# A change to a kernel

A Trainium2 kernel in Tile. Each change is traced through the code before it is run; then its result is given, and at the end why.

## The inputs

From the reference program:

~~~python
kernel_name = 'mk_adj_preln_d4_adj_128_24b017'
~~~

The reference program's inputs, by name, type and shape:

~~~text
x: float32 [2708, 128]
adj: float32 [2708, 2708]
L0_gnn_W1: float32 [128, 128]
L0_gnn_b1: float32 [128]
L0_gnn_W2: float32 [128, 128]
L0_gnn_b2: float32 [128]
L1_gnn_W: float32 [128, 128]
L1_gnn_a: float32 [1, 256]
L2_gnn_W_self: float32 [128, 128]
L2_gnn_W_neigh: float32 [128, 128]
L3_gnn_kernel: float32 [128, 128]
L3_gnn_bias: float32 [128]
~~~

## The kernel

This version passes the check below. Parts that the changes do not touch are left out, as marked.

~~~python
from contextlib import ExitStack
import concourse.bass as bass
import concourse.tile as tile
from concourse import mybir
from concourse.masks import make_identity
from concourse._compat import with_exitstack
F32 = mybir.dt.float32
U32 = mybir.dt.uint32
BF16 = mybir.dt.bfloat16
AF = mybir.ActivationFunctionType
ALU = mybir.AluOpType
AX = mybir.AxisListType
PSUM = bass.MemoryType.PSUM
DRAM = bass.MemoryType.DRAM
P = 128
TOPK = 4
PER = P - 2
BIG = float(2**23)
@with_exitstack
def kernel_body(
    ctx: ExitStack,
    tc: tile.TileContext,
# ... lines 23 to 35 left out
):
    nc = tc.nc
    N, D = x.shape
    assert D == P
    T = -(-N // P)
    TAIL = N - (T - 1) * P
    KBS = [(k0, min(512, N - k0)) for k0 in range(0, N, 512)]
    NKB = len(KBS)
    GROUPS = [(t, min(t + 4, T)) for t in range(0, T, 4)]
    L0_RES = 5
    TAIL_RES = 6
    def width(t):
        return TAIL if t == T - 1 else P
    def cols(t):
        return slice(t * P, t * P + width(t))
    consts = ctx.enter_context(tc.tile_pool(name="consts", bufs=1))
    keep = ctx.enter_context(tc.tile_pool(name="keep", bufs=1))
    small = ctx.enter_context(tc.tile_pool(name="small", bufs=2))
    lay = ctx.enter_context(tc.tile_pool(name="lay", bufs=1))
    big = ctx.enter_context(tc.tile_pool(name="big", bufs=4))
    dram = ctx.enter_context(tc.tile_pool(name="dram", bufs=1, space=DRAM))
    ps_s = ctx.enter_context(tc.tile_pool(name="ps_s", bufs=2, space=PSUM))
    ps_a = ctx.enter_context(tc.tile_pool(name="ps_a", bufs=1, space=PSUM))
    def pin(ins):
        return tc.keep_in_program_order(ins)
    resident = {}
    pools = {}
    def chunk(i):
        if i in resident:
            return resident[i]
        if i >= T - pools["n"]:
            c = resident[i] = pools["res"].tile([P, N + 1], F32, name=f"res{i}")
        else:
            c = big.tile([P, N + 1], F32, name="chunk", tag="big")
        pin(nc.sync.dma_start(c[: width(i), :N], adjT[i * P : i * P + width(i), :]))
        if i == T - 1:
            pools["apart"] = True
        return c
    def last_rows():
        pools["apart"] = False
        for g in range(1, 4):
            pin(
                nc.sync.dma_start(
                    resident[T - 1][32 * g : 32 * g + TAIL, :N], adjT[(T - 1) * P :, :]
                )
            )
    def spread(y, queue):
        for g in range(1, 4):
            queue.dma_start(y[32 * g : 32 * g + TAIL, T - 1, :], y[:TAIL, T - 1, :])
    rows_open = ExitStack()
    res_rows = rows_open.enter_context(tc.tile_pool(name="rows", bufs=1))
    pools.update(res=res_rows, n=L0_RES)
    xs = keep.tile([P, T, D], F32, name="xs")
    nc.vector.memset(xs[:, T - 1, :], 0.0)
    pin(nc.sync.dma_start(xs[:, : T - 1, :], x[: (T - 1) * P, :].rearrange("(t p) f -> p t f", p=P)))
    FIRST = 4
    for i in range(FIRST):
        resident[i] = chunk(i)
        if i == 0:
            pin(nc.sync.dma_start(xs[:TAIL, T - 1, :], x[(T - 1) * P :, :]))
    ident = consts.tile([P, P], F32, name="ident")
    make_identity(nc, ident)
    ones = consts.tile([P, P], F32, name="ones")
    nc.vector.memset(ones, 1.0)
    ln_eps = consts.tile([P, 1], F32, name="ln_eps")
    nc.vector.memset(ln_eps, 1e-5)
    d2_eps = consts.tile([P, 1], F32, name="d2_eps")
    nc.vector.memset(d2_eps, 1e-10)
    def load_w(name, w):
        t = consts.tile([P, P], F32, name=name)
        nc.gpsimd.dma_start(t, w)
        return t
    def load_b(name, b):
        t = consts.tile([P, P], F32, name=name)
        nc.gpsimd.dma_start(t, bass.AP(tensor=b.tensor, offset=b.offset, ap=[[0, P], [1, P]]))
        return t
# ... lines 112 to 116 left out
    a_nat = consts.tile([P, 2], F32, name="a_nat")
# ... lines 118 to 121 left out
    ident_b = consts.tile([P, P], BF16, name="ident_b")
    nc.vector.tensor_copy(ident_b, ident)
    ones_b = consts.tile([P, P], BF16, name="ones_b")
    nc.vector.memset(ones_b, 1.0)
    node_id = consts.tile([P, T], F32, name="node_id")
    nc.gpsimd.iota(node_id, [[P, T]], base=0, channel_multiplier=1, allow_small_or_imprecise_dtypes=True)
    behind = consts.tile([P, T], F32, name="behind")
    nc.gpsimd.iota(behind[:, : T - 1], [[-P, T - 1]], base=N - P, channel_multiplier=0, allow_small_or_imprecise_dtypes=True)
    nc.vector.memset(behind[:, T - 1 :], 0.0)
    starts = consts.tile([P, T - 1], F32, name="starts")
    nc.gpsimd.iota(starts, [[PER, T - 1]], base=PER, channel_multiplier=0, allow_small_or_imprecise_dtypes=True)
    forty = consts.tile([P, 1], F32, name="forty")
    nc.vector.memset(forty, 40.0)
    zero = consts.tile([P, 2 * T], F32, name="zero")
    nc.vector.memset(zero, 0.0)
    tri = consts.tile([P, P], BF16, name="tri")
# ... lines 138 to 142 left out
    from_2 = consts.tile([P, P], F32, name="from_2")
    nc.gpsimd.iota(from_2, [[1, P]], base=-2, channel_multiplier=0, allow_small_or_imprecise_dtypes=True)
    tiles = consts.tile([P, T], F32, name="tiles")
    nc.gpsimd.iota(tiles, [[1, T]], base=0, channel_multiplier=0, allow_small_or_imprecise_dtypes=True)
    no_id = consts.tile([P, T], F32, name="no_id")
    no_r = consts.tile([P, T], F32, name="no_r")
    for v, base, fill in ((no_id, N - 1, 1e6), (no_r, N + 1, -1e5)):
        nc.gpsimd.affine_select(
            out=v, in_=zero[:, :T], pattern=[[-PER, T]], compare_op=ALU.is_ge, fill=fill, base=base, channel_multiplier=-1
        )
    nc.vector.memset(no_r[:2, :], -1e5)
    LAST = -(-(N - (T - 1) * PER + 3) // 16) * 16
    HALF = KBS[NKB // 2][0]
    table = dram.tile([P * (T - 1) + LAST, N + 1], F32, name="table")
    turn = [0]
    def evacuate(dst, src):
        turn[0] ^= 1
        if turn[0]:
            nc.vector.tensor_copy(dst, src)
        else:
            nc.scalar.copy(dst, src)
    def acc(b):
        return ps_a.tile([P, 512], F32, name=f"acc{b}")
    def warm(p, n):
        for _ in range(n):
            pin(
                nc.tensor.matmul(
                    p, ident_b, ident_b[:, None, :].to_broadcast([P, 4, P]), start=True, stop=True
                )
            )
    def span(g):
        return slice(GROUPS[g][0] * P, min(GROUPS[g][1] * P, N))
    def layernorm_relu(dst, g):
        t0, t1 = GROUPS[g]
        n = t1 - t0
        st = small.tile([P, 4, 6], F32, name="ln_st")
        mv = small.tile([P, 4, 2], F32, name="ln_mv")
        rs = small.tile([P, 4], F32, name="ln_rs")
        for t in range(t0, t1):
            nc.vector.bn_stats(st[:, t - t0, :], xs[:, t, :])
            nc.vector.bn_aggr(mv[:, t - t0, :], st[:, t - t0, :])
        root = nc.scalar.activation(rs[:, :n], mv[:, :n, 1], AF.Sqrt, bias=ln_eps)
        nc.vector.reciprocal(rs[:, :n], rs[:, :n])
        nm = small.tile([P, 4], F32, name="ln_nm")
        nc.vector.scalar_tensor_tensor(
            nm[:, :n], mv[:, :n, 0], -1.0, rs[:, :n], op0=ALU.mult, op1=ALU.mult
        )
        for t in range(t0, t1):
            o = t - t0
            nc.scalar.activation(
                dst[:, t, :],
                xs[:, t, :],
                AF.Relu,
                scale=rs[:, o : o + 1],
                bias=nm[:, o : o + 1],
            )
        return root
    def scale_nodes(dst, src, v, t0, t1):
        nc.vector.tensor_tensor(
            dst[:, t0:t1, :],
            src[:, t0:t1, :],
            v[:, t0:t1, None].to_broadcast([P, t1 - t0, D]),
            ALU.mult,
        )
    def inv_sqrt(name, v):
        r = small.tile([P, T], F32, name=name + "_s")
        nc.scalar.activation(r, v, AF.Sqrt)
        d = keep.tile([P, T], F32, name=name)
        nc.vector.reciprocal(d, r)
        return d
    def transposed(dst, src, g, copy=evacuate):
        t0, t1 = GROUPS[g]
        p = ps_s.tile([P, 512], F32, name="ps")
        for t in range(t0, t1):
            o = (t - t0) * P
            nc.tensor.transpose(
                p[:, o : o + width(t)], src[: width(t), t, :], ident[: width(t), : width(t)]
            )
        copy(dst[:, span(g)], p[:, : span(g).stop - span(g).start])
    def node_product(srcT, w, g, use, behind=False):
        t0, t1 = GROUPS[g]
        p = ps_s.tile([P, 4, P], F32, name="ps")
        for t in range(t0, t1):
            if w is None:
                nc.tensor.transpose(p[: width(t), t - t0, :], srcT[:, cols(t)], ident)
            else:
                mm = nc.tensor.matmul(
                    p[: width(t), t - t0, :], srcT[:, cols(t)], w, start=True, stop=True
                )
                if behind and t == t0:
                    pin(mm)
        for t in range(t0, t1):
            use(t, p[: width(t), t - t0, :])
    def aggregate(y, done, more=None, kept=0, back=1, first=1):
        out = [acc(b) for b in range(NKB)]
        last = T - pools["n"]
        def product(i, b):
            k0, n = KBS[b]
            r = slice(32 * (b % 4), 32 * (b % 4) + TAIL) if i == T - 1 else slice(0, P)
            nc.tensor.matmul(
                out[b][:, :n],
                y[r, i, :],
                chunk(i)[r, k0 : k0 + n],
                start=(i == 0),
                stop=(i == T - 2),
            )
        for i in range(last):
            if more is not None:
                more(i)
            resident[i] = chunk(i)
            if i > 2 and T - 1 in resident and pools["apart"]:
                last_rows()
            for b in range(NKB):
                product(i, b)
            if i < last - kept:
                del resident[i]
            if i >= back and (i - back) % 2 == 0:
                absent = [j for j in range(last, T) if j not in resident]
                for j in absent[: first if i == back else 1]:
                    chunk(j)
        if more is not None:
            for i in range(last, T):
                more(i)
        for b in range(NKB):
            product(T - 1, b)
        for b in range(NKB):
            for i in range(last, T - 1):
                product(i, b)
            if b:
                done(b - 1, out)
        done(NKB - 1, out)
    NG = len(GROUPS)
    degs = keep.tile([P, T], F32, name="degs")
    nc.vector.memset(degs, 1.0)
    l0 = ExitStack()
    res = l0.enter_context(tc.tile_pool(name="l0_res", bufs=1))
    sums = [ps_s.tile([P, 512], F32, name="ps") for _ in range(2)]
    h0 = lay.tile([P, T, D], F32, name="h0", tag="Z")
    h0T = lay.tile([P, N], F32, name="h0T", tag="T")
    y1 = lay.tile([P, T, D], F32, name="y1", tag="Y")
    hw2 = lay.tile([P, T, D], F32, name="hw2", tag="H")
    nc.vector.memset(y1[:, T - 1, :], 0.0)
    nc.vector.memset(hw2[:, T - 1, :], 0.0)
    def weighted(g, part):
        t0, t1 = GROUPS[g]
        if part == 0:
            p = acc(g % 2)
            for t in range(t0, t1):
                o = (t - t0) * P
                mm = nc.tensor.transpose(
                    p[:, o : o + width(t)], h0[: width(t), t, :], ident[: width(t), : width(t)]
                )
                if t == t0:
                    pin(mm)
            nc.scalar.copy(h0T[:, span(g)], p[:, : span(g).stop - span(g).start])
            return
        dst, w = ((y1, w1), (hw2, w2))[part - 1]
        p = acc(2 * part + g % 2)
        for t in range(t0, t1):
            o = (t - t0) * P
            mm = nc.tensor.matmul(
                p[: width(t), o : o + P], h0T[:, cols(t)], w, start=True, stop=True
            )
            if t == t0:
                pin(mm)
        for a, e, n in ((t0, min(t1, T - 1), P), (max(t0, T - 1), t1, TAIL)):
            if a < e:
                (nc.scalar.copy, nc.vector.tensor_copy)[part - 1](
                    dst[:n, a:e, :],
                    p[:n, (a - t0) * P : (e - t0) * P].rearrange("p (t f) -> p t f", f=P),
                )
    for g in range(NG):
        layernorm_relu(h0, g)
    for n_, i in enumerate([*range(T - 2), T - 1, T - 2]):
        c = chunk(i)
        w = width(i)
        if 3 <= n_ < 3 + 3 * NG:
            weighted((n_ - 3) // 3, (n_ - 3) % 3)
        for b, (k0, n) in enumerate(KBS):
            g = 32 * (b % 4)
            nc.tensor.matmul(
                sums[b // 4][g : g + 32, :n],
                ones[:w, :32],
# ... lines 326 to 329 left out
        if i < FIRST:
            del resident[i]
        if n_ >= T - 6:
            warm(acc(0), 3)
    sum_rows = lay.tile([P, 1024], F32, name="sum_rows", tag="U")
    for half, p0, p1 in ((0, 0, 128), (1, 0, 32 * (NKB - 5)), (1, 32 * (NKB - 5), 32 * (NKB - 4))):
        n = KBS[4 * half + p0 // 32][1]
        evacuate(sum_rows[p0:p1, 512 * half : 512 * half + n], sums[half][p0:p1, :n])
    for g0, g1 in [(0, 4)] + [(b, b + 1) for b in range(4, NKB)]:
        pd = acc(max(g0 - 3, 0))
        r0, r1 = 32 * (g0 % 4), 32 * (g0 % 4 + g1 - g0)
# ... lines 341 to 357 left out
    for t0, t1 in GROUPS:
        scale_nodes(y1, y1, dinv, t0, t1)
    spread(y1, nc.gpsimd)
    uT = lay.tile([P, N], F32, name="u1T", tag="U")
    z = lay.tile([P, T, D], F32, name="z", tag="Z")
    zT = lay.tile([P, N], F32, name="zT", tag="T")
    sq = keep.tile([P, T, 1], F32, name="sq")
    parts = [res.tile([P, 4, 4, 32], BF16, name=f"parts{i}") for i in range(2)]
    for v in parts:
        nc.vector.memset(v, 0.0)
    rest = res.tile([P, T, 2], F32, name="rest")
    sq_rows = res.tile([P, N], BF16, name="sq_rows")
    nc.vector.memset(z[:, T - 1, :], 0.0)
    def make_z(t, p):
        w = width(t)
        nc.vector.scalar_tensor_tensor(
            z[:w, t, :], p, dinv[:w, t : t + 1], b1[:w, :], op0=ALU.mult, op1=ALU.add
        )
    def to_z(g, s1):
        t0, t1 = GROUPS[g]
        k0, n = KBS[g]
# ... lines 379 to 382 left out
        for t in range(t0, t1):
            junk = small.tile([P, D], F32, name="junk")
# ... lines 385 to 390 left out
        def four(v):
            return v.to_broadcast([P, n, 4])
# ... lines 393 to 399 left out
        p = ps_s.tile([P, 512], F32, name="ps")
# ... lines 401 to 412 left out
    wgT = consts.tile([P, P], F32, name="wgT")
    wga = consts.tile([P, 2], F32, name="wga")
    rep = consts.tile([P, P], F32, name="rep")
    wrow = consts.tile([P, P], F32, name="wrow")
    p = ps_s.tile([P, 512], F32, name="ps")
    pin(nc.tensor.transpose(p[:, :P], wg, ident))
    nc.vector.tensor_copy(wgT, p[:, :P])
    p = ps_s.tile([P, 512], F32, name="ps")
    nc.tensor.matmul(p[:, :2], wgT, a_nat, start=True, stop=True)
    nc.vector.tensor_copy(wga, p[:, :2])
    nc.vector.tensor_scalar(rep, ones, wga[:, 1:2], None, op0=ALU.mult)
    nc.tensor.matmul(
        p[:, P : 2 * P], wga[:, 1:2].to_broadcast([P, P]), ident, start=True, stop=True
    )
    nc.vector.tensor_copy(wrow, p[:, P : 2 * P])
    top_v = res.tile([P, T, 8], F32, name="top_v")
    top_i = res.tile([P, T, 8], U32, name="top_i")
    LATE = T - 5
    strips = []
    nc.vector.memset(top_v[:, T - 1, :], 0.0)
    def strip(t):
        if t == LATE:
            i = T - L0_RES
            del resident[i]
            return res_rows.tile([P, N + 1], F32, name=f"strip{t}", tag=f"res{i}")[:, :N]
        if LATE < t < LATE + 3:
            return lay.tile([P, N], F32, name=f"strip{t}", tag="UZ"[t - LATE - 1])
        return big.tile([P, N + 1], F32, name="strip", tag="big")[:, :N]
    for t in range(T):
        w = width(t)
        s = strip(t)
        zz = [acc(b) for b in range(NKB)]
        for bs in (range(4), range(4, NKB)):
            for b in bs:
                k0, n = KBS[b]
                mm = nc.tensor.matmul(
                    zz[b][:w, :n], zT[:, cols(t)], zT[:, k0 : k0 + n], start=True, stop=False
                )
                if t == 1 and b == 0:
                    pin(mm)
            for b in bs:
                k0, n = KBS[b]
                g = 32 * (b % 4)
                nc.tensor.matmul(
                    zz[b][:w, :n],
                    ones_b[g : g + 3, :w],
                    sq_rows[g : g + 3, k0 : k0 + n],
                    start=False,
                    stop=True,
                )
                copied = nc.scalar.copy(s[:w, k0 : k0 + n], zz[b][:w, :n])
        strips.append(s)
        nc.vector.max(top_v[:w, t, :], s[:w, :])
        if t < LATE:
            nc.vector.max_index(top_i[:w, t, :], top_v[:w, t, :], s[:w, :])
# ... lines 468 to 470 left out
    near_u = res.tile([P, T, TOPK], U32, name="near_u")
    near_t = small.tile([P, T, TOPK], U32, name="near_t")
    def row_numbers(w, t0, t1):
        i, q, u = (v[:w, t0:t1, :TOPK] for v in (top_i, near_t, near_u))
        nc.vector.tensor_scalar(q, i, 7, None, op0=ALU.logical_shift_right)
        nc.vector.tensor_scalar(u, i, 127, None, op0=ALU.bitwise_and)
        nc.vector.scalar_tensor_tensor(u, u, float(T), q, op0=ALU.mult, op1=ALU.add)
    def find_last(t):
        w = width(t)
        pin(nc.vector.max_index(top_i[:w, t, :], top_v[:w, t, :], strips[t][:w, :]))
    sim = res.tile([P, T, TOPK], F32, name="sim")
    pin(
        nc.vector.scalar_tensor_tensor(
            sim, top_v[:, :, :TOPK], -2.0, sq.to_broadcast([P, T, TOPK]), op0=ALU.mult, op1=ALU.add
        )
    )
    pin(nc.vector.tensor_scalar(sim, sim, 0.0, None, op0=ALU.max))
    nc.scalar.activation(sim, sim, AF.Ln, bias=d2_eps)
    nc.scalar.activation(sim, sim, AF.Exp, scale=0.5)
    nc.scalar.activation(sim, sim, AF.Exp, scale=-0.5)
    row_numbers(P, 0, LATE)
    deg2 = small.tile([P, T, 1], F32, name="deg2")
    pin(nc.vector.tensor_reduce(deg2, sim, AX.X, ALU.add))
    deg2s = small.tile([P, T], F32, name="deg2s")
    pin(nc.vector.tensor_tensor(deg2s, deg2[:, :, 0], degs, ALU.add))
    dinv2 = keep.tile([P, T], F32, name="dinv2")
    nc.scalar.activation(deg2s, deg2s, AF.Ln)
    nc.scalar.activation(dinv2, deg2s, AF.Exp, scale=-0.5)
    warm(acc(5), 16)
    y2 = lay.tile([P, T, D], F32, name="y2", tag="Y")
    ydr = dram.tile([P * T, D], F32, name="ydr")
    for i in range(2):
        resident[i] = chunk(i)
    for t0, t1 in ((0, 9), (9, 17), (17, T)):
        for t in range(t0, t1):
            if t % 5 in (1, 3):
                scaled = nc.scalar.mul(y2[:, t, :], hw2[:, t, :], dinv2[:, t : t + 1])
            else:
                nc.vector.tensor_scalar(
                    y2[:, t, :], hw2[:, t, :], dinv2[:, t : t + 1], None, op0=ALU.mult
                )
        pin(
            nc.sync.dma_start(
                ydr.rearrange("(p t) f -> p t f", t=T)[:, t0:t1, :], y2[:, t0:t1, :]
            )
        )
# ... lines 517 to 520 left out
    row_numbers(P, LATE, T - 1)
    row_numbers(TAIL, T - 1, T)
    simd = res.tile([P, T, TOPK], F32, name="simd")
    nc.vector.tensor_tensor(
        simd, sim, dinv2[:, :, None].to_broadcast([P, T, TOPK]), ALU.mult
    )
    near_p = res.tile([P, 1], U32, name="near_p")
    simd_p = res.tile([P, 1], F32, name="simd_p")
    nc.vector.memset(near_p, 0)
    nc.vector.memset(simd_p, 0.0)
    for k in range(TOPK):
        for dst, src in ((near_p, near_u), (simd_p, simd)):
            nc.scalar.dma_start(dst[32 * k : 32 * k + TAIL, :], src[:TAIL, T - 1, k : k + 1])
    four_w = res.tile([P, 32], F32, name="four_w")
    nc.vector.tensor_tensor(four_w, ident[:, 0:32], ident[:, 32:64], ALU.add)
    nc.vector.tensor_tensor(four_w, four_w, ident[:, 64:96], ALU.add)
    nc.vector.tensor_tensor(four_w, four_w, ident[:, 96:128], ALU.add)
    def gathered(idx):
        g = res.tile([P, D], F32, name="gath", bufs=23)
        nc.gpsimd.indirect_dma_start(
            out=g[: idx.shape[0], :],
            out_offset=None,
            in_=ydr[:, :],
            in_offset=bass.IndirectOffsetOnAxis(ap=idx, axis=0),
        )
        return g
    def add_near(t, late=False):
        if t == T - 1:
            g = gathered(near_p)
            nc.vector.tensor_scalar(four_w, four_w, simd_p, None, op0=ALU.mult)
            p = ps_s.tile([P, 512], F32, name="ps")
            nc.tensor.matmul(p[:TAIL, :P], four_w[:, :TAIL], g, start=True, stop=True)
            nc.vector.tensor_tensor(xs[:TAIL, t, :], xs[:TAIL, t, :], p[:TAIL, :P], ALU.add)
            return
        for k in range(TOPK):
            g = gathered(near_u[:, t, k : k + 1])
            term = nc.vector.scalar_tensor_tensor(
                xs[:, t, :],
                g,
                simd[:, t, k : k + 1],
                xs[:, t, :],
                op0=ALU.mult,
                op1=ALU.add,
            )
            if late and k == 0:
                pin(term)
    def vec(name, n=T, dt=F32):
        return keep.tile([P, n], dt, name=name)
    u2T = lay.tile([P, N], F32, name="u2T", tag="U")
    h1 = lay.tile([P, T, D], F32, name="h1", tag="H")
    hT = lay.tile([P, N], F32, name="h1T", tag="T")
    row_all = lay.tile([P, N], F32, name="row_all", tag="Z")
    r_nat, c_nat = vec("r_nat"), vec("c_nat")
    nc.vector.memset(r_nat[:, T - 1 :], -1e30)
    nc.vector.memset(c_nat[:, T - 1 :], -1e30)
    def add_l0(t, p):
        w = width(t)
        nc.vector.scalar_tensor_tensor(
            xs[:w, t, :], p, dinv2[:w, t : t + 1], xs[:w, t, :], op0=ALU.mult, op1=ALU.add
        )
    def to_x1(g, s2):
        k0, n = KBS[g]
        nc.scalar.copy(u2T[:, k0 : k0 + n], s2[g][:, :n])
        node_product(u2T, None, g, add_l0)
    own = keep.tile([P, T, P], BF16, name="own")
    r_ps = []
    def terms(g):
        t0, t1 = GROUPS[g]
        k0, n = KBS[g]
        if not r_ps:
            r_ps.append(acc(0))
        transposed(hT, h1, g, nc.scalar.copy)
        p = ps_s.tile([P, 512], F32, name="ps")
        nc.tensor.matmul(p[:, :n], rep, hT[:, k0 : k0 + n], start=True, stop=True)
        nc.scalar.copy(row_all[:, k0 : k0 + n], p[:, :n])
        for t in range(t0, t1):
            nc.tensor.transpose(
                r_ps[0][: width(t), t : t + 1], row_all[:1, cols(t)], ident[:1, :1]
            )
        nc.vector.tensor_copy(r_nat[:, t0:t1], r_ps[0][:, t0:t1])
    def last_terms(g):
        t0, t1 = GROUPS[g]
        k0, n = KBS[g]
        prod = res.tile([P, 4, D], F32, name="prod")
        nc.vector.tensor_tensor(
            prod[:, : t1 - t0, :],
            h1[:, t0:t1, :],
            wrow[:, None, :].to_broadcast([P, t1 - t0, D]),
            ALU.mult,
        )
        e = min(t1, T - 1)
        nc.vector.tensor_reduce(r_nat[:, t0:e], prod[:, : e - t0, :], AX.X, ALU.add)
        if e < t1:
            nc.vector.tensor_reduce(
                r_nat[:TAIL, e:t1], prod[:TAIL, e - t0 : t1 - t0, :], AX.X, ALU.add
            )
        p = ps_s.tile([P, 512], F32, name="ps")
        for t in range(t0, t1):
            w = width(t)
            o = (t - t0) * P
            nc.tensor.transpose(
                p[:, o : o + w], r_nat[:w, t : t + 1].to_broadcast([w, P]), ident[:w, :w]
            )
        return nc.scalar.copy(row_all[:, k0 : k0 + n], p[:, :n])
    c_ps = []
    def column_terms(g):
        if not c_ps:
            c_ps.append(acc(1))
        for t in range(*GROUPS[g]):
            pin(
                nc.tensor.matmul(
                    c_ps[0][: width(t), t : t + 1], hT[:, cols(t)], wga[:, 0:1], start=True, stop=True
                )
            )
    def own_tiles(g, pool, eng=nc.vector):
        t0, t1 = GROUPS[g]
        for c0, c1, w in ((t0, min(t1, T - 1), P), (max(t0, T - 1), t1, TAIL)):
            n = c1 - c0
            if n <= 0:
                continue
            rows_ = row_all[:w, c0 * P : c0 * P + n * w].rearrange("p (t f) -> p t f", f=w)
            mine = r_nat[:w, c0:c1, None].to_broadcast([w, n, w])
            eq = pool.tile([P, 4, P], BF16, name="eq", tag="spare")[:w, :n, :w]
            pin(nc.vector.tensor_tensor(eq, rows_, mine, ALU.is_equal))
            eng.tensor_tensor(
                eq, eq, tri[:w, None, :w].to_broadcast([w, n, w]), ALU.mult
            )
            o = own[:w, c0:c1, :w]
            nc.vector.tensor_tensor(o, rows_, mine, ALU.is_le)
            eng.tensor_tensor(o, o, eq, ALU.subtract)
    late = {0: (15,), 1: (16,), 2: (17,), 3: (18, 19), 4: ()}
    def done_l0(g, s2):
        to_x1(g, s2)
        if g < NG - 1:
            layernorm_relu(h1, g)
            for t in late[g]:
                add_near(t, late=True)
        if 1 <= g < NG - 1:
            terms(g - 1)
        if g == NG - 1:
            last_terms(g - 1)
        if g > 2:
            column_terms(g - 3)
        if g in (2, 3):
            own_tiles(g - 2, res)
    for t in range(15):
        add_near(t)
    aggregate(y2, done_l0, lambda i: spread(y2, nc.sync) if i == 4 else None, kept=4, back=7)
    transposed(hT, h1, NG - 2, nc.scalar.copy)
    column_terms(NG - 3)
    for t in reversed(range(GROUPS[-1][0], T)):
        add_near(t, late=True)
    layernorm_relu(h1, NG - 1)
    last_row = last_terms(NG - 1)
    transposed(hT, h1, NG - 1, nc.scalar.copy)
    column_terms(NG - 2)
    with tc.issue_after(last_row.ins):
        tables = nc.scalar.preload_act_table_set("natural_log_exp_and_others")
    l0.close()
    l1 = ExitStack()
    flags = l1.enter_context(tc.tile_pool(name="l1_flags", bufs=3))
    spare = l1.enter_context(tc.tile_pool(name="l1_spare", bufs=1))
    row_turn = [0]
    def rowtile(name):
        i = row_turn[0]
        row_turn[0] = (i + 1) % L0_RES
        return res_rows.tile([P, N + 1], F32, name=name, tag=f"res{T - L0_RES + i}")
    cnt, cn, rs_ps = (acc(2), acc(3)), acc(4), acc(5)
    def node_max(name, v, p):
        hi = small.tile([P, 1], F32, name="hi_n")
        nc.vector.tensor_reduce(hi, v, AX.X, ALU.max)
        nc.tensor.matmul(p, hi.to_broadcast([P, P]), ident, start=True, stop=True)
        top = vec(name, 1)
        nc.vector.tensor_reduce(top, p, AX.X, ALU.max)
        return top
    rmax = node_max("rmax", r_nat, r_ps[0][:, 256:384])
    r_n = vec("r_n")
    nc.vector.tensor_scalar(r_n, r_nat, rmax, None, op0=ALU.subtract)
    w_n = vec("w_n")
    with tc.issue_after(tables.ins):
        nc.scalar.activation(w_n, r_n, AF.Exp, scale=0.01)
    id_ps = acc(0)
    later = vec("later")
    nc.vector.memset(later[:, T - 1 :], 0.0)
    rank = vec("rank")
    nc.vector.memset(rank[:, T - 1 :], 0.0)
    seen = lay.tile([P, N], BF16, name="seen", tag="H")
    tot = [ps_s.tile([P, 512], F32, name="ps") for _ in range(2)]
    QUARTER = N // 4
    SPLIT = QUARTER // 2
    assert N % 4 == 0
    def tiles_before(q, n):
        m = q.shape[1]
        ge = spare.tile([P, m, n, T - 1], F32, name=f"ge{n}", tag="spare")
        nc.vector.tensor_tensor(
            ge,
            q[:, :, :, None].to_broadcast([P, m, n, T - 1]),
            starts[:, None, None, :].to_broadcast([P, m, n, T - 1]),
            ALU.is_ge,
        )
        qt = small.tile([P, m, n], F32, name="qt", bufs=1)
        nc.vector.tensor_reduce(qt, ge, AX.X, ALU.add)
        return qt
    def place(t):
        w = width(t)
        rt = r_nat[:w, t : t + 1]
        a, e = t * P, t * P + w
        def count(mask, c0, c1, first):
            b = c0 // 512
            g = 32 * (b % 4)
            nc.tensor.matmul(
                cnt[b // 4][g : g + 32, c0 - 512 * b : c1 - 512 * b],
                ones_b[:w, :32],
                mask,
                start=(t == 0 and first),
                stop=(c1 == e and c1 in (512 * b + 512, N)),
            )
        count(own[:w, t, :w], a, e, True)
        if e < N:
            mk = flags.tile([P, N], BF16, name="mask")
            if t in (2, 6):
                nc.vector.tensor_scalar(
                    mk[:w, e:],
                    row_all[:w, e:],
                    rt,
                    0.0,
                    op0=ALU.is_le,
                    op1=ALU.add,
                    accum_out=later[:w, t : t + 1],
                )
            else:
                nc.vector.tensor_scalar(mk[:w, e:], row_all[:w, e:], rt, None, op0=ALU.is_le)
                nc.scalar.activation(
                    seen[:w, e:], mk[:w, e:], AF.Copy, accum_out=later[:w, t : t + 1]
                )
            for b, (k0, n) in enumerate(KBS):
                c0, c1 = max(e, k0), k0 + n
                if c0 < c1:
                    count(mk[:w, c0:c1], c0, c1, k0 > a)
    def places_of(b):
        t0, t1 = GROUPS[b]
        n = KBS[b][1]
        g = 32 * (b % 4)
        mine = spare.tile([P, 512], F32, name="mine", bufs=2)
        nc.vector.tensor_copy(mine[g : g + 1, :n], cnt[b // 4][g : g + 1, :n])
        for t in range(t0, t1):
            w = width(t)
            o = (t - t0) * P
            nc.tensor.matmul(
                cn[:w, t : t + 1],
                mine[g : g + 1, o : o + w],
                ones[g : g + 1, :1],
                start=True,
                stop=True,
            )
        nc.vector.tensor_tensor(
            later[:, t0:t1], behind[:, t0:t1], later[:, t0:t1], ALU.subtract
        )
        for c0, c1, w in ((t0, min(t1, T - 1), P), (max(t0, T - 1), t1, TAIL)):
            if c0 < c1:
                nc.vector.tensor_tensor(
                    rank[:w, c0:c1], cn[:w, c0:c1], later[:w, c0:c1], ALU.add
                )
        m = t1 - t0
        eng = nc.vector if b == NG - 1 else nc.gpsimd
        qt = tiles_before(rank[:, t0:t1, None], 1)
        at = small.tile([P, 4], F32, name="at")
# ... lines 788 to 790 left out
        hot = spare.tile([P, 4, P], F32, name="hot", tag="mine", bufs=2)
# ... lines 792 to 797 left out
        put = spare.tile([P, 4, 3, T], F32, name="put")
# ... lines 799 to 803 left out
        )
        for c, v in enumerate((node_id, r_n)):
            eng.tensor_tensor(
                put[:, :m, c, :],
# ... lines 808 to 811 left out
        for t in range(t0, t1):
            w = width(t)
            for o, c0, c in ((id_ps, 2, 0), (rs_ps, 0, 1)):
                nc.tensor.matmul(
                    o[: P - c0, :T],
                    hot[:w, t - t0, c0:],
                    put[:w, t - t0, c, :],
                    start=(t == 0),
                    stop=(t == T - 1),
                )
    here = sorted(resident)
    todo = here + [t for t in range(T) if t not in resident]
    assert len(here) == 4 + L0_RES
    def total_chunk(t, n):
        if t in resident:
            return resident.pop(t)
        if n < 2 or n > 10:
            tag = "YU"[n % 2]
            c = lay.tile([P, N], F32, name="chunk" + tag, tag=tag)
        elif n < 6:
            c = big.tile([P, N + 1], F32, name="chunk", tag="big")
        else:
            c = rowtile("chunk")
        w = width(t)
        pin(nc.sync.dma_start(c[:w, :N], adjT[t * P : t * P + w, :]))
        return c
    def total(x_):
        t = todo[x_]
        w = width(t)
        c = early.pop(t, None) or total_chunk(t, x_ - len(here))
        for half in range(2):
            for g in range(4):
                k0 = QUARTER * g + SPLIT * half
                n = (SPLIT, QUARTER - SPLIT)[half]
                nc.tensor.matmul(
                    tot[half][32 * g : 32 * g + 32, :n],
                    w_n[:w, t : t + 1].to_broadcast([w, 32]),
# ... lines 849 to 853 left out
    def node_terms():
        column_terms(NG - 1)
        nc.vector.tensor_copy(c_nat[:, : T - 1], c_ps[0][:, : T - 1])
        nc.vector.tensor_copy(c_nat[:TAIL, T - 1 :], c_ps[0][:TAIL, T - 1 : T])
        cmax = node_max("cmax", c_nat, c_ps[0][:, 384:512])
        nc.vector.tensor_scalar(cmx, cmax, rmax, -1.0, op0=ALU.add, op1=ALU.mult)
        c_n = vec("c_n")
        nc.vector.tensor_scalar(c_n, c_nat, rmax, None, op0=ALU.add)
        nc.vector.tensor_scalar(hb, c_n, 0.0, -0.495, op0=ALU.max, op1=ALU.mult)
        nc.scalar.activation(s_n, c_n, AF.Exp, scale=0.99)
        nc.scalar.activation(sig, hb, AF.Exp)
    cmx = vec("cmx", 1)
    s_n, sig, hb = vec("s_n"), vec("sig"), vec("hb")
    done = 0
    for t in range(T):
        place(t)
        if t % 4 == 3 or t == T - 1:
            places_of(t // 4)
        if t in (2, 5, 8, 11):
            own_tiles(2 + t // 3, spare, nc.gpsimd)
        if t == 16:
            node_terms()
        if 1 <= t <= len(here) + 4 or t in (15, 16, 18, 20):
            total(done)
            done += 1
    moving = []
    def row_place():
        m = big.tile([P, N + 1], F32, name="mov", tag="big")
        moving.append(m)
        return m
    first = row_place()
    nc.gpsimd.memset(first[0:1, :N], 0.0)
    nc.gpsimd.memset(first[:, N : N + 1], 0.0)
    nc.gpsimd.memset(first[0:1, N : N + 1], 1.0)
    for x_ in range(done, T):
        total(x_)
    assert not resident
    sg = lay.tile([P, N], BF16, name="sg", tag="H")
    signs = vec("signs")
    nc.vector.memset(signs[:, T - 1 :], 0.0)
    def signs_of(t):
        w = width(t)
        pin(
            nc.scalar.activation(
                sg[:w, :],
                row_all[:w, :],
                AF.Sign,
                bias=c_nat[:w, t : t + 1],
                accum_out=signs[:w, t : t + 1],
            )
        )
    for t in range(4):
        signs_of(t)
    src_u, rs = vec("src_u", dt=U32), vec("rs")
    nc.vector.tensor_tensor(src_u[:PER, :], id_ps[:PER, :T], no_id[:PER, :], ALU.add)
    def fetch(t):
        m = moving[t] if t < len(moving) else row_place()
        if t:
            pin(nc.vector.memset(m[:, N : N + 1], 0.0))
        nc.gpsimd.indirect_dma_start(
            out=m[2:, :N],
            out_offset=None,
            in_=adjT[:, :],
            in_offset=bass.IndirectOffsetOnAxis(ap=src_u[:PER, t : t + 1], axis=0),
            bounds_check=N - 1,
            oob_is_err=False,
        )
    for t in range(3):
        fetch(t)
    nc.vector.tensor_tensor(rs, rs_ps[:, :T], no_r, ALU.add)
    tots = spare.tile([P, QUARTER], F32, name="tots", tag="spare")
    for half in range(2):
# ... lines 926 to 928 left out
    for g in range(4):
        nc.sync.dma_start(
            first[1:2, QUARTER * g : QUARTER * (g + 1)], tots[32 * g : 32 * g + 1, :]
        )
    wk = vec("wk")
    nc.vector.scalar_tensor_tensor(wk, degs, 0.0, w_n, op0=ALU.not_equal, op1=ALU.mult)
    pw, nw, kn = vec("pw"), vec("nw"), vec("kn")
    nc.scalar.activation(pw, rs, AF.Exp)
    nc.scalar.activation(nw, rs, AF.Exp, scale=0.01)
    nc.vector.tensor_scalar(kn, rs, cmx, None, op0=ALU.max)
    nc.scalar.activation(kn, kn, AF.Exp, scale=-0.99)
    nc.vector.tensor_scalar(pw, pw, pick[:, 0:1], None, op0=ALU.add)
    nc.vector.tensor_scalar(nw, nw, -1.0, pick[:, 1:2], op0=ALU.mult, op1=ALU.add)
    wt = lay.tile([P, T, P], F32, name="wt", tag="U")
    nc.vector.tensor_copy(wt[:, :, 0], pw)
    nc.vector.tensor_copy(wt[:, :, 1], nw)
    def weights(g):
        t0, t1 = GROUPS[g]
        p = ps_s.tile([P, 512], F32, name="ps")
        for t in range(t0, t1):
            o = (t - t0) * P
            mm = nc.tensor.matmul(
                p[:, o : o + P],
                kn[:, t : t + 1].to_broadcast([P, P]),
                ident,
                start=True,
                stop=True,
            )
            if t == t0:
                pin(mm)
        for t in range(t0, t1):
            o = (t - t0) * P
# ... lines 961 to 968 left out
    xw = lay.tile([P, T, D], F32, name="xw", tag="Y")
    def keep_xw(t, p):
        nc.vector.tensor_copy(xw[: width(t), t, :], p)
    q = keep.tile([P, T, 2], F32, name="q")
    hi_u, lo_u = vec("hi_u", dt=U32), vec("lo_u", dt=U32)
    def row_places():
        nc.vector.tensor_scalar(q[:, :, 0], signs, 0.5, N / 2 - 0.25, op0=ALU.mult, op1=ALU.add)
        nc.vector.tensor_scalar(q[:, :, 0], q[:, :, 0], BIG, None, op0=ALU.add)
        nc.vector.tensor_scalar(q[:, :, 0], q[:, :, 0], -BIG, None, op0=ALU.add)
        nc.vector.tensor_scalar(q[:, :, 1], q[:, :, 0], -1.0, None, op0=ALU.add)
        qt = tiles_before(q, 2)
        nc.vector.scalar_tensor_tensor(q, qt, 2.0, q, op0=ALU.mult, op1=ALU.add)
        nc.vector.tensor_scalar(hi_u, q[:, :, 0], 2.0, None, op0=ALU.add)
        nc.vector.tensor_scalar(lo_u, q[:, :, 1], 2.0, None, op0=ALU.add)
    EKBS = KBS[:-1] + [(KBS[-1][0], KBS[-1][1] + 1)]
# ... lines 984 to 988 left out
        for b, (k0, n) in enumerate(EKBS):
# ... lines 990 to 1009 left out
    pin(nc.vector.tensor_scalar(row_all, row_all, rmax, 0.99, op0=ALU.subtract, op1=ALU.mult))
    pin(nc.scalar.activation(row_all, row_all, AF.Exp, bias=forty))
# ... lines 1012 to 1018 left out
    fin = l1.enter_context(tc.tile_pool(name="l1_fin", bufs=1))
    py = [acc(b) for b in range(NKB)]
    rows, factors = {}, {}
    def fetch_rows(t):
        w = width(t)
        lo = big.tile([P, N + 1], F32, name="lo", tag="big")
        hi = fin.tile([P, N + 1], F32, name="hi", bufs=6)
        for dst, idx in ((lo, lo_u), (hi, hi_u)):
            nc.gpsimd.indirect_dma_start(
                out=dst[:w, :],
                out_offset=None,
                in_=table[:, :],
                in_offset=bass.IndirectOffsetOnAxis(ap=idx[:w, t : t + 1], axis=0),
            )
        rows[t] = lo, hi
    def interpolation(ts):
        n = len(ts)
        v = small.tile([P, 2, 5], F32, name="lam", bufs=3)
# ... lines 1037 to 1057 left out
    def parts_of(t):
        return [slice(0, HALF), slice(HALF, N)] if t in (0, T - 2) else [slice(0, N)]
# ... lines 1060 to 1086 left out
        for b, (k0, n) in enumerate(KBS):
# ... lines 1088 to 1096 left out
    before = []
# ... lines 1098 to 1109 left out
    pools.update(res=tl.enter_context(tc.tile_pool(name="t_res", bufs=1)), n=TAIL_RES)
    yT = lay.tile([P, N], F32, name="yT", tag="U")
    attended = lay.tile([P, T, D], F32, name="attended", tag="Y")
    for b, (k0, n) in enumerate(KBS):
        evacuate(yT[:, k0 : k0 + n], py[b][:, :n])
    def attend(t, p):
        w = width(t)
        nc.vector.tensor_scalar(attended[:w, t, :], p, wk[:w, t : t + 1], None, op0=ALU.mult)
        if t == T - 1:
            spread(attended, nc.gpsimd)
    def ahead(step, lead):
        def more(i):
            if i == 0:
                for g in range(min(lead + 1, NG)):
                    step(g)
            elif i % 4 == 0 and i // 4 + lead < NG:
                step(i // 4 + lead)
        return more
    rdeg = keep.tile([P, T], F32, name="rdeg")
    nc.vector.tensor_scalar(rdeg, degs, 1.0, None, op0=ALU.max)
    nc.vector.reciprocal(rdeg, rdeg)
    u3T = lay.tile([P, N], F32, name="u3T", tag="U")
    h2 = lay.tile([P, T, D], F32, name="h2", tag="H")
    h2T = lay.tile([P, N], F32, name="h2T", tag="T")
    def add_x(t, p):
        w = width(t)
        nc.vector.tensor_tensor(xs[:w, t, :], p, xs[:w, t, :], ALU.add)
    def to_h2(g, s3):
        k0, n = KBS[g]
        evacuate(u3T[:, k0 : k0 + n], s3[g][:, :n])
        node_product(u3T, None, g, add_x)
        layernorm_relu(h2, g)
        if g == NG - 1:
            spread(h2, nc.gpsimd)
    aggregate(
        attended, to_h2, ahead(lambda g: node_product(yT, None, g, attend), 1), back=3, first=3
    )
    def own(i):
        if i % 2 == 0 and 4 <= i < 4 + 2 * NG:
            g = (i - 4) // 2
            transposed(h2T, h2, g)
            node_product(h2T, ws, g, add_x)
    u4T = lay.tile([P, N], F32, name="u4T", tag="U")
    h3 = lay.tile([P, T, D], F32, name="h3", tag="Y")
    def add_l2(t, p):
        w = width(t)
        nc.vector.scalar_tensor_tensor(
            xs[:w, t, :], p, rdeg[:w, t : t + 1], xs[:w, t, :], op0=ALU.mult, op1=ALU.add
        )
    def to_h3(g, s4):
        k0, n = KBS[g]
        evacuate(u4T[:, k0 : k0 + n], s4[g][:, :n])
        node_product(u4T, wn, g, add_l2)
        layernorm_relu(h3, g)
        if g == NG - 1:
            spread(h3, nc.gpsimd)
    aggregate(h2, to_h3, own)
    u5T = lay.tile([P, N], F32, name="u5T", tag="Z")
    def add_l3(t, p):
        w = width(t)
        r = small.tile([P, D], F32, name="l3")
# ... lines 1171 to 1182 left out
    def to_out(g, s5):
        k0, n = KBS[g]
        evacuate(u5T[:, k0 : k0 + n], s5[g][:, :n])
        node_product(u5T, w3, g, add_l3)
    aggregate(h3, to_out)
_INS = [
# ... lines 1189 to 1201 left out
def kernel(**inputs):
# ... lines 1203 to 1209 left out
    for name in _INS:
# ... lines 1211 to 1213 left out
        args.append(
            nc.dram_tensor(
# ... lines 1216 to 1218 left out
    o = nc.dram_tensor(
# ... lines 1220 to 1226 left out
~~~

## The check

Each version is built for the chip and then run in the instruction-level simulator with its race detector on. The run must end, and the outputs must be finite and agree with the reference within bounds. A version can fail by a data race, a semaphore race, a deadlock, NaN or inf, wrong values, a read of memory that it has not written, or a refusal by the build. The simulator fills memory that was never written with NaN and refuses most reads of bytes that still belong to an earlier tile. Tile gives a tile its slot at its first write; tiles of one tag take their slots in the order in which the code first writes them, while other ready work may be reordered; a deadlock over slots is found when the kernel is built. The race detector takes semaphore waits and drains, with what follows from them, as order. Queue order serves between TensorE's matmuls and transposes, except in the row-tile case below; on another engine it does not order a compute instruction's write after an earlier compute instruction's read, whatever the distance. It also counts as data races, when nothing orders them, two engines on one PSUM bank and 32-partition quadrant, reads included; two matmuls from different row tiles of one tiling mode into one bank and quadrant; and two Pool instructions in which different Q7 cores both read or both write the same 16 partitions, the cores being counted from each operand's start partition. A wait on an engine's compute instruction covers its earlier compute instructions. Most reads of SBUF or PSUM bytes last written under another tensor's name are refused, padding included.

## Change 1, to the kernel above

~~~diff
--- before.py
+++ after.py
@@ -233,19 +233,52 @@
                     pin(mm)
         for t in range(t0, t1):
             use(t, p[: width(t), t - t0, :])
+    def chunk_product(out, y, i, b, c):
+        k0, n = KBS[b]
+        r = slice(32 * (b % 4), 32 * (b % 4) + TAIL) if i == T - 1 else slice(0, P)
+        nc.tensor.matmul(
+            out[b][:, :n], y[r, i, :], c[r, k0 : k0 + n], start=(i == 0), stop=(i == T - 2)
+        )
+    HB = NKB // 2
+    MID = KBS[HB][0]
+    MT = MID // P
+    def half_chunk(i, h):
+        c = big.tile([P, N + 1], F32, name="chunk", tag="big")
+        fill_half(c, i, h)
+        return c
+    def fill_half(c, i, h):
+        k = slice(h * MID, (MID, N)[h])
+        pin(nc.sync.dma_start(c[: width(i), k], adjT[i * P : i * P + width(i), k]))
+    def aggregate_halves(y, done, more, kept, ahead):
+        out = [acc(b) for b in range(NKB)]
+        last = T - pools["n"]
+        for h in range(2):
+            banks = range(HB * h, HB + HB * h)
+            for i in range(last):
+                more(h, i)
+                c = ahead.pop(i, None) or half_chunk(i, h)
+                for b in banks:
+                    chunk_product(out, y, i, b, c)
+                if h and i >= last - kept:
+                    resident[i] = c
+                if h and not i:
+                    done(HB - 1, out)
+            if h:
+                for i in range(last - kept, last):
+                    fill_half(resident[i], i, 0)
+            for b in banks:
+                chunk_product(out, y, T - 1, b, chunk(T - 1))
+            for b in banks:
+                for i in range(last, T - 1):
+                    chunk_product(out, y, i, b, chunk(i))
+                if b > HB * h:
+                    done(b - 1, out)
+        done(NKB - 1, out)
     def aggregate(y, done, more=None, kept=0, back=1, first=1):
         out = [acc(b) for b in range(NKB)]
         last = T - pools["n"]
         def product(i, b):
-            k0, n = KBS[b]
-            r = slice(32 * (b % 4), 32 * (b % 4) + TAIL) if i == T - 1 else slice(0, P)
-            nc.tensor.matmul(
-                out[b][:, :n],
-                y[r, i, :],
-                chunk(i)[r, k0 : k0 + n],
-                start=(i == 0),
-                stop=(i == T - 2),
-            )
+            chunk_product(out, y, i, b, chunk(i))
         for i in range(last):
             if more is not None:
                 more(i)
@@ -499,8 +532,7 @@
     warm(acc(5), 16)
     y2 = lay.tile([P, T, D], F32, name="y2", tag="Y")
     ydr = dram.tile([P * T, D], F32, name="ydr")
-    for i in range(2):
-        resident[i] = chunk(i)
+    ahead_l0 = {i: half_chunk(i, 0) for i in range(2)}
     for t0, t1 in ((0, 9), (9, 17), (17, T)):
         for t in range(t0, t1):
             if t % 5 in (1, 3):
@@ -648,24 +680,84 @@
             o = own[:w, c0:c1, :w]
             nc.vector.tensor_tensor(o, rows_, mine, ALU.is_le)
             eng.tensor_tensor(o, o, eq, ALU.subtract)
-    late = {0: (15,), 1: (16,), 2: (17,), 3: (18, 19), 4: ()}
+    later, after = vec("later"), vec("after")
+    nc.vector.memset(later[:, T - 1 :], 0.0)
+    nc.gpsimd.tensor_copy(after, behind)
+    cnt = []
+    def count(mask, c0, c1, first, t):
+        b = c0 // 512
+        g = 32 * (b % 4)
+        if not cnt:
+            cnt.append(acc(2))
+        nc.tensor.matmul(
+            cnt[b // 4][g : g + 32, c0 - 512 * b : c1 - 512 * b],
+            ones_b[: width(t), :32],
+            mask,
+            start=(t == 0 and first),
+            stop=(c1 == t * P + width(t) and c1 in (512 * b + 512, N)),
+        )
+    def count_all(mk, a, e, t):
+        for b, (k0, n) in enumerate(KBS):
+            c0, c1 = max(a, k0), min(k0 + n, e)
+            if c0 < c1:
+                count(mk[:, c0 - a : c1 - a], c0, c1, k0 > t * P, t)
+    early_masks = []
+    def place_early(t):
+        if not early_masks:
+            early_masks.append(res.tile([P, N], BF16, name="early_masks", tag="sq_rows"))
+        count(own[:, t, :], t * P, t * P + P, True, t)
+        a = t * P + P
+        if a < MID:
+            o = (MID - P) * (t % 2)
+            mk = early_masks[0][:, o : o + MID - a]
+            nc.vector.tensor_scalar(
+                mk,
+                row_all[:, a:MID],
+                r_nat[:, t : t + 1],
+                0.0,
+                op0=ALU.is_le,
+                op1=ALU.add,
+                accum_out=later[:, t : t + 1],
+            )
+            count_all(mk, a, MID, t)
     def done_l0(g, s2):
         to_x1(g, s2)
         if g < NG - 1:
             layernorm_relu(h1, g)
-            for t in late[g]:
-                add_near(t, late=True)
-        if 1 <= g < NG - 1:
+        if g == NG - 2:
             terms(g - 1)
         if g == NG - 1:
             last_terms(g - 1)
-        if g > 2:
-            column_terms(g - 3)
-        if g in (2, 3):
-            own_tiles(g - 2, res)
-    for t in range(15):
+            column_terms(2)
+    def between(h, i):
+        if not h:
+            if i == 4:
+                spread(y2, nc.sync)
+            if i == 7:
+                chunk(T - L0_RES)
+            return
+        if i in (3, 5, 7):
+            add_near(MT + (i - 3) // 2, late=True)
+            terms((i - 3) // 2)
+        if i in (5, 7, 9):
+            own_tiles((i - 5) // 2, res)
+        if i == 9:
+            add_near(MT + 3, late=True)
+        if 9 <= i < 15:
+            place_early(2 * (i - 9))
+            place_early(2 * (i - 9) + 1)
+        if i in (11, 13, 15):
+            add_near(MT + 4 + (i - 11) // 2, late=True)
+        if i in (14, 15):
+            column_terms(i - 14)
+        if i == 16:
+            nc.vector.tensor_tensor(
+                after[:, :MT], behind[:, :MT], later[:, :MT], ALU.subtract
+            )
+            add_near(MT + 7, late=True)
+    for t in range(MT):
         add_near(t)
-    aggregate(y2, done_l0, lambda i: spread(y2, nc.sync) if i == 4 else None, kept=4, back=7)
+    aggregate_halves(y2, done_l0, between, 4, ahead_l0)
     transposed(hT, h1, NG - 2, nc.scalar.copy)
     column_terms(NG - 3)
     for t in reversed(range(GROUPS[-1][0], T)):
@@ -685,7 +777,8 @@
         i = row_turn[0]
         row_turn[0] = (i + 1) % L0_RES
         return res_rows.tile([P, N + 1], F32, name=name, tag=f"res{T - L0_RES + i}")
-    cnt, cn, rs_ps = (acc(2), acc(3)), acc(4), acc(5)
+    cnt.append(acc(3))
+    cn, rs_ps = acc(4), acc(5)
     def node_max(name, v, p):
         hi = small.tile([P, 1], F32, name="hi_n")
         nc.vector.tensor_reduce(hi, v, AX.X, ALU.max)
@@ -700,8 +793,6 @@
     with tc.issue_after(tables.ins):
         nc.scalar.activation(w_n, r_n, AF.Exp, scale=0.01)
     id_ps = acc(0)
-    later = vec("later")
-    nc.vector.memset(later[:, T - 1 :], 0.0)
     rank = vec("rank")
     nc.vector.memset(rank[:, T - 1 :], 0.0)
     seen = lay.tile([P, N], BF16, name="seen", tag="H")
@@ -724,39 +815,17 @@
     def place(t):
         w = width(t)
         rt = r_nat[:w, t : t + 1]
-        a, e = t * P, t * P + w
-        def count(mask, c0, c1, first):
-            b = c0 // 512
-            g = 32 * (b % 4)
-            nc.tensor.matmul(
-                cnt[b // 4][g : g + 32, c0 - 512 * b : c1 - 512 * b],
-                ones_b[:w, :32],
-                mask,
-                start=(t == 0 and first),
-                stop=(c1 == e and c1 in (512 * b + 512, N)),
-            )
-        count(own[:w, t, :w], a, e, True)
+        e = t * P + w
+        if t >= MT:
+            count(own[:w, t, :w], t * P, e, True, t)
+        e = max(e, MID)
         if e < N:
-            mk = flags.tile([P, N], BF16, name="mask")
-            if t in (2, 6):
-                nc.vector.tensor_scalar(
-                    mk[:w, e:],
-                    row_all[:w, e:],
-                    rt,
-                    0.0,
-                    op0=ALU.is_le,
-                    op1=ALU.add,
-                    accum_out=later[:w, t : t + 1],
-                )
-            else:
-                nc.vector.tensor_scalar(mk[:w, e:], row_all[:w, e:], rt, None, op0=ALU.is_le)
-                nc.scalar.activation(
-                    seen[:w, e:], mk[:w, e:], AF.Copy, accum_out=later[:w, t : t + 1]
-                )
-            for b, (k0, n) in enumerate(KBS):
-                c0, c1 = max(e, k0), k0 + n
-                if c0 < c1:
-                    count(mk[:w, c0:c1], c0, c1, k0 > a)
+            mk = flags.tile([P, N - MID], BF16, name="mask")[:w, : N - e]
+            nc.vector.tensor_scalar(mk, row_all[:w, e:], rt, None, op0=ALU.is_le)
+            nc.scalar.activation(
+                seen[:w, e:], mk, AF.Copy, accum_out=later[:w, t : t + 1]
+            )
+            count_all(mk, e, N, t)
     def places_of(b):
         t0, t1 = GROUPS[b]
         n = KBS[b][1]
@@ -774,7 +843,7 @@
                 stop=True,
             )
         nc.vector.tensor_tensor(
-            later[:, t0:t1], behind[:, t0:t1], later[:, t0:t1], ALU.subtract
+            later[:, t0:t1], after[:, t0:t1], later[:, t0:t1], ALU.subtract
         )
         for c0, c1, w in ((t0, min(t1, T - 1), P), (max(t0, T - 1), t1, TAIL)):
             if c0 < c1:
@@ -869,8 +938,8 @@
         place(t)
         if t % 4 == 3 or t == T - 1:
             places_of(t // 4)
-        if t in (2, 5, 8, 11):
-            own_tiles(2 + t // 3, spare, nc.gpsimd)
+        if t in (1, 4, 7):
+            own_tiles(3 + t // 3, spare, nc.gpsimd)
         if t == 16:
             node_terms()
         if 1 <= t <= len(here) + 4 or t in (15, 16, 18, 20):
@@ -882,7 +951,7 @@
         moving.append(m)
         return m
     first = row_place()
-    nc.gpsimd.memset(first[0:1, :N], 0.0)
+    pin(nc.gpsimd.memset(first[0:1, :N], 0.0))
     nc.gpsimd.memset(first[:, N : N + 1], 0.0)
     nc.gpsimd.memset(first[0:1, N : N + 1], 1.0)
     for x_ in range(done, T):
~~~

### Trace

1. The diff, hunk by hunk.
 - `chunk_product`, `half_chunk`, `fill_half` and `aggregate_halves` are added. They use tag `big` (4 slots), `acc(0..5)`, `resident`, and matmuls over half the banks at a time.
 - `product` inside `aggregate` becomes a call of `chunk_product`.
 - The two prefetched chunks become half chunks in `ahead_l0`.
 - `late` goes. `later` moves up, and `after`, `cnt`, `count`, `count_all`, `early_masks` (tag `sq_rows`) and `place_early` appear.
 - `done_l0` shrinks and `between(h, i)` takes its work. The L0 call becomes `aggregate_halves(y2, done_l0, between, 4, ahead_l0)`.
 - `cnt.append(acc(3))` replaces the pair; the old `later` allocation and memset go.
 - `place` starts masks at `max(e, MID)`; `places_of` reads `after`; the `own_tiles` calls become t in (1, 4, 7); one memset is pinned.

2. Sizes. The `late` table and `reversed(range(GROUPS[-1][0], T))` imply GROUPS[-1][0] = 20, so NG = 6 and NKB = 6. T lies in 21..24 and TAIL is at most 32, because `spread` packs it in 32-row strips. HB = 3, MID = 1536 and MT = 12 hold for any such N. T = 22, N = 2708, TAIL = 20 is a consistent sample and is used below.

3. Slots of `big`. With n = 5, last = 17. In h = 0, i = 0 and 1 are popped from `ahead`; 2..16 rotate over four slots, each slot's next DMA waiting for matmuls already issued. In h = 1, 0..16 rotate again and 13..16 stay in `resident`. `fill_half` writes columns 0..1535 of those four, taking no new slot. Later, `here` is 13..21, nine entries, and the assert wants 4 + 5. No slot cycle appears.

4. Does every resident row still arrive? Chunk 17 was dropped by `del resident[i]` in `strip` and is loaded again by `chunk(T - L0_RES)` at h = 0, i = 7, before its use. Rows 18..20 stay from the degree pass.
 For chunk 21, `chunk` does `c[: width(i), :N]`, so only partitions 0..19 are written, and sets `pools["apart"] = True`. Partitions 32, 64 and 96 onward are filled only by `last_rows()`.
 The old loop called that under `if i > 2 and T - 1 in resident and pools["apart"]`. `aggregate_halves` has no such line, and neither does `between`, which carries only the `spread(y2, nc.sync)` copy of the left operand.

5. Who reads those partitions? `chunk_product(out, y, T - 1, b, chunk(T - 1))` with b = 1 takes `r = slice(32, 52)` from `c`. In printed code no write to resident[21][32:52] precedes it: the degree pass reads `c[:w]`, and `chunk` returns the resident tile untouched.
 Could an unprinted line fill them? Lines 468-470 and 517-520, among others, are hidden before the aggregate. The guard `i > 2` can matter only where row T-1 is resident on entry and still apart. Later tail aggregates load it around i = 9, or enter with `apart` False. That points at L0 as the user of the guard, strongly but not with certainty. This suspicion stays open at "very likely".

6. PSUM reuse. `done(2)` runs in h = 1 at i = 0, after bank 2's last product, so `acc(2)` is free for `cnt` at i = 9. `terms(0)` takes `acc(0)` at i = 3, after `done(0)`. `column_terms(0)` takes `acc(1)` at i = 14, after `done(1)`. Banks 3, 4 and 5 still hold sums, and `cnt[1]`, `cn` and `rs_ps` take those names only after the aggregate. No bank has two open owners.

7. `early_masks`: [P, 2708] BF16 under the tag of `sq_rows`, the same size. Odd t uses offset 1408; for t = 1 the length is 1536 - 256 = 1280, ending at 2688, within 2708. Even t ends at most at 1408 (t = 0), so the halves are disjoint. `sq_rows` has its last reads in the distance matmuls, and its release covers them.

8. Order in `between`: `terms(0..2)` at i = 3, 5, 7; `own_tiles(0..2)` at 5, 7, 9; `place_early(0)` follows `own_tiles(2)` at i = 9. Row_all columns below 1536 and r_nat tiles 0..11 are therefore ready. `add_near` covers 12..15 at i = 3, 5, 7, 9, then 16..18 and 19, before the `layernorm_relu` calls that need them.

9. Count flags. For t = 0, `count(own[:, 0, :], 0, 128, True, 0)` starts quadrant 0; `count_all` starts b = 1 and 2 with `k0 > 0`. `place(0)` has e = 1536 and starts b = 3, 4, 5. Each quadrant is opened once, so the accumulation holds.

10. `later`. The only memset is `later[:, T - 1 :]`. In `place_early` the accumulator write sits under `if a < MID`.
 - t = 0: a = 128, writes column 0.
 - t = 5: a = 768, writes column 5.
 - t = 10: a = 1408, writes column 10.
 - t = 11: a = 11*128 + 128 = 1536, which is not below 1536, so column 11 is not written.

 At h = 1, i = 16, `nc.vector.tensor_tensor(after[:, :MT], behind[:, :MT], later[:, :MT], ALU.subtract)` reads columns 0..11.

11. Could column 11 have another writer? `place(11)` writes it through `accum_out`, but only after the aggregate ends; the earlier read cannot be moved behind it, since that write follows the read in program order. `vec("later")` is a fresh tile of `keep`, with one buffer and its own name. In the old code `later` was read only in `places_of`, after `place` wrote each column below T-1. So 128 words are read unwritten, on every schedule, with T = 22. The consequence runs on in the code: `places_of(2)` subtracts from `after[:, 11]`, and rank of tile 11 comes from it.

12. Remaining operands. `nc.gpsimd.tensor_copy(after, behind)` is SBUF to SBUF, legal on GpSimd. The mask of `place` in [P, N - MID] holds at most 1172 columns, and e >= 1536 always. `own_tiles(3..5)` at t = 1, 4, 7 precedes `place(12)`, `place(16)` and `place(20)`. These raise no further fault.

13. Weighing. Two reads of never-written bytes stand. The rows 32..51 of the last chunk come first in program order and are very likely. Column 11 of `later` is certain from printed lines alone. Both have one kind: memory read before anything wrote it. The forecast is a failure on such a read; reporting as a NaN is the nearest alternative.

Verdict before the run: it reads memory that it has not written, or goes out of bounds (chance of passing: 3 in 100).

### Result

The version read memory that it had not written, or went out of bounds.

~~~text
RuntimeError: Attempt to read data for sbuf tensor later_1708 (id: 182) accessed memory that's partially uninitialized
~~~

## Trying a fix

Steps 10 and 11 found this fault: the tensor `later_1708` of the message is `later`, and its unwritten part is column 11, read at `i == 16`. The repair supplies zero there beforehand. Steps 4 and 5 name a like omission, the guarded `last_rows()`, which is restored too.

~~~diff
--- before.py
+++ after.py
@@ -257,4 +257,6 @@
             for i in range(last):
                 more(h, i)
+                if i > 2 and T - 1 in resident and pools["apart"]:
+                    last_rows()
                 c = ahead.pop(i, None) or half_chunk(i, h)
                 for b in banks:
@@ -682,5 +684,5 @@
             eng.tensor_tensor(o, o, eq, ALU.subtract)
     later, after = vec("later"), vec("after")
-    nc.vector.memset(later[:, T - 1 :], 0.0)
+    nc.vector.memset(later, 0.0)
     nc.gpsimd.tensor_copy(after, behind)
     cnt = []
~~~

With zeros in `later`, `after[:, 11]` equals `behind[:, 11]`, which is right because tile 11 has no early mask; `place(11)` then overwrites its own column. The guard fills the row strips of the last chunk before their first product and does nothing if a left-out line already did so. No tile or slot is added. The remaining risk is a later fault in the moved counts or in PSUM reuse that the first stop hid. Chance of passing: 80 in 100.

The patched version passed the check.

The pass confirms the zeros in `later`; the patched version was not run on a chip. Ending the subtract at column 10 would also do, since `after` already holds `behind`. "a like omission" guesses at left-out lines and goes against the failing run, as the hindsight shows; the pass does not prove that hunk. It "does nothing" only where `last_rows()` itself ran, clearing `apart`.

## Why change 1 failed

The rule, that unwritten bytes may not be read by a VectorE instruction such as this subtract, comes from the check and the message. In the original kernel `later` was read only in `places_of`, after `place` had written each column below T - 1 that it reads.

By the code, a chip (not run) would subtract whatever the SBUF held, and `after[:, 11]` feeds `rank`, so tile 11's places would probably be wrong.

The trace in hindsight. Steps 10 and 11 decided it.

Step 5 is false where it holds the missing `last_rows()` to be "very likely" a fault. Step 13 repeats it: "Two reads of never-written bytes stand"; one does. In the failing run the subtract at h = 1, i = 16 needs the columns from `place_early`, and so `terms` and sums whose bank 1 already includes the product with rows 32 to 51 of chunk T - 1. That product ran without a refusal, so those rows had been written before, probably by `last_rows()` in a left-out `aggregate` call on `y1`. Step 5 guessed from the `i > 2` guard, about lines left out before the aggregate. The pass of the patched version alone would not settle this, since it carries the guard again.

To carry over. When a change adds an earlier read of a whole column range of a tile, run the new writer's guard at every index of the range, the last one included: a column whose piece has zero length is skipped, so it must be given its value beforehand or left out of the read.
